# A change to a kernel

A Trainium2 kernel in raw Bass. Each change is traced through the code before it is run; then its result is given, and at the end why.

## The inputs

From the reference program:

~~~python
kernel_name = 'mk_vit_tower_d1_tok_img2048_r4_af148f'
~~~

The reference program's inputs, by name, type and shape:

~~~text
x: float32 [8, 256, 64, 2]
L0_tok_log_dt: float32 [256]
L0_tok_log_w_real: float32 [256, 64]
L0_tok_w_imag: float32 [256, 64]
L0_attn_w_q: float32 [512, 2048]
L0_attn_w_k: float32 [512, 512]
L0_attn_w_v: float32 [512, 512]
L0_attn_w_o: float32 [2048, 512]
L0_ffn_select_weight: float32 [8, 512, 8]
L0_ffn_select_mean_diff: float32 [8, 512]
L0_ffn_imp_center: float32 [8]
L0_ffn_imp_slope: float32 [8]
L0_ffn_lora_update: float32 [8, 512, 8]
L0_ffn_lora_degen: float32 [8, 512, 8]
L0_ffn_bias_w: float32 [8, 512]
L0_ffn_debias_w: float32 [8, 512]
~~~

## The kernel

This version passes the check below. Parts that the changes do not touch are left out, as marked.

~~~python
from contextlib import ExitStack
import numpy as np
import concourse.bass as bass
from concourse import mybir
F32 = mybir.dt.float32
F32R = mybir.dt.float32r
I32 = mybir.dt.int32
ALU = mybir.AluOpType
ACT = mybir.ActivationFunctionType
AX = mybir.AxisListType
P = 128
NB = 8
S = 256
# ... lines 14 to 18 left out
KC = D // P
TT = S // P
WC = HD + HD + QH * HD
NE, SE, HE = 8, 8, 8
FC = NE * SE + NE + NE * HE
MC = NE * HE + NE
LE = 8
TYPES = 3
# ... lines 27 to 32 stand in the diff
ROUND = 1.5 * 2.0 ** 23
C_COS, C_SIN, C_MASK, C_ID, C_L, C_RANK, C_ONES, C_QUARTER, C_POW = 0, 256, 512, 768, 896, 920, 928, 1056, 1057
C_ALL = 1059
def constants():
    inv = (1.0 / 10000.0 ** (np.arange(0, HD, 2) / HD)).astype(np.float32)
    ang = (np.arange(S, dtype=np.float32)[None, :] * np.concatenate([inv, inv])[:, None]).astype(np.float32)
    c = np.zeros((P, C_ALL), np.float32)
    c[:, C_COS:C_COS + S] = np.cos(ang.astype(np.float64))
    sign = np.where(np.arange(HD) < HD // 2, -1.0, 1.0)[:, None]
    c[:, C_SIN:C_SIN + S] = sign * np.sin(ang.astype(np.float64))
# ... lines 43 to 45 left out
    c[:, C_L:C_L + TYPES * LE] = np.concatenate([np.arange(8), 8 * np.arange(8), 64 * np.arange(8)])[None, :]
# ... lines 47 to 54 left out
def rope_view(j):
    if j == 0:
        return (lambda t: t[:, 0, :]), (lambda c: c), (lambda t: t[:, 0, :]), (lambda t: t[:, 0:S])
    h = slice(2 * j - 1, 2 * j + 1)
    return ((lambda t: t[:, h, :]), (lambda c: c.unsqueeze(1).to_broadcast([P, 2, S])), (lambda t: t[:, h, P:S]),
# ... lines 60 to 66 left out
def steps(engine, body):
    for g in range(NG):
        for lo, hi in RUNS[g]:
            if hi - lo == 1:
                body(g, lo, lo)
            else:
                with engine.Fori(lo, hi) as b:
                    body(g, b, lo)
# ... lines 75 to 84 left out
def tower(nc, mix_c, mix_s, log_dt, log_wr, w_im, w_qkv, w_o, w_gate, w_gmul, w_upd, centers, slopes, consts, out):
    x_dram = nc.dram_tensor("mixed", [S, NB, D], F32, kind="Internal").ap()
    top = ExitStack()
    with top:
        def sem(name):
            return top.enter_context(nc.semaphore(name))
        def sb(name, shape, dt=F32, stack=top):
            return stack.enter_context(nc.sbuf_tensor(name, shape, dt))
        banks = [top.enter_context(nc.psum_tensor(f"bank{k}", [P, 512], F32)) for k in range(4)]
        pair = top.enter_context(nc.psum_tensor("bank_pair", [P, 2, 512], F32))
# ... lines 95 to 100 stand in the diff
        raw = sb("raw", [P, 2, WC])
        cst = sb("cst", [P, C_ALL])
        cosT = cst[:, C_COS:C_COS + S]
        sinT = cst[:, C_SIN:C_SIN + S]
        mask = cst[:, C_MASK:C_MASK + 2 * P]
        ident = cst[:, C_ID:C_ID + P]
        ones = cst[:, C_ONES:C_ONES + P]
# ... lines 108 to 115 left out
        vtab = sb("vtab", [P, NQ, 2, 64], F32, mixer)
        vrot = sb("vrot", [P, NQ, 2, 64], F32, mixer)
        utab = sb("utab", [P, NQ, 2, 64], F32, mixer)
        ptab = sb("ptab", [P, NQ, 2, 64], F32, mixer)
        pa = sb("pa", [P, NQ, 2, 64], F32, mixer)
        pb = sb("pb", [P, NQ, 2, 64], F32, mixer)
        cre = sb("cre", [P, NQ, 64], F32, mixer)
        cim = sb("cim", [P, NQ, 2, 64], F32, mixer)
        early = ExitStack()
        mag = sb("mag", [P, TYPES, P, LE], F32, early)
        lg = sb("lg", [P, 2, P], F32, early)
# ... lines 127 to 130 left out
        ki = sb("ki", [P, 2, P], I32, early)
        early.close()
        bt = [sb(f"bt{k}", [P, 2, QH8, 64], F32, mixer) for k in range(2)]
        g1 = [sb(f"g1{k}", [P, 2, QH8, 64], F32, mixer) for k in range(2)]
        g2 = [sb(f"g2{k}", [P, 2, QH8, 64], F32, mixer) for k in range(2)]
        st = [sb(f"st{k}", [P, 2, QH8 // 2, 64], F32, mixer) for k in range(2)]
        raw_more = sb("raw_more", [P, 2, WC], F32, mixer)
        small = ExitStack()
        ang = sb("ang", [P, TYPES, P, LE], F32, small)
# ... lines 140 to 146 stand in the diff
        wim = sb("wim", [P, P], F32, scratch)
        rho = sb("rho", [P, P], F32, scratch)
        turn = sb("turn", [P, P], F32, scratch)
        em1 = sb("em1", [P, P], F32, scratch)
        sin1 = sb("sin1", [P, P], F32, scratch)
        cos1 = sb("cos1", [P, P], F32, scratch)
        half = sb("half", [P, P], F32, scratch)
        ar = sb("ar", [P, P], F32, scratch)
        ai = sb("ai", [P, P], F32, scratch)
        dr = sb("dr", [P, P], F32, scratch)
        ndr = sb("ndr", [P, P], F32, scratch)
        ndi = sb("ndi", [P, P], F32, scratch)
        nrm = sb("nrm", [P, P], F32, scratch)
        wsq = sb("wsq", [P, P], F32, scratch)
        t0 = sb("t0", [P, P], F32, scratch)
# ... lines 162 to 169 left out
        def carve(flat):
            views, at = {}, 0
            for name, shape in sizes.items():
                n = int(np.prod(shape))
                part = flat[:, at:at + n]
# ... lines 175 to 229 left out
            engine.wait_ge(w_lo, n + 1 - by_dve)
            if by_dve:
                engine.wait_ge(w_lo_dve, by_dve)
        def raw_turn(n):
            return sum(raw_slot(m) == raw_slot(n) for m in range(n + 1))
        cst_in, par_in, mix_in, gate_in = sem("cst_in"), sem("par_in"), sem("mix_in"), sem("gate_in")
        raw_in = [sem(f"raw_in{k}") for k in range(6)]
# ... lines 237 to 245 stand in the diff
            [sem("xd_out0"), sem("xd_out1")])
        x_first, x_second, x_third, x_rest = sem("x_first"), sem("x_second"), sem("x_third"), sem("x_rest")
        pw_done, cw_mm, cw_done = sem("pw_done"), sem("cw_mm"), sem("cw_done")
        ln_st, ln_var, ln_pool, ln_rstd, xn_ready = (
            sem("ln_stats"), sem("ln_var"), sem("ln_pool"), sem("ln_rstd"), sem("xn_ready"))
        xt_ready, xt_hi, xt_lo = sem("xt_ready"), sem("xt_hi_done"), sem("xt_lo_done")
        proj, swapped, kq_cos, rot_sin, kq_rot, kq_hi, kq_lo = (
            sem("proj_ready"), sem("swapped"), sem("kq_cos"), sem("rot_sin"), sem("kq_rotated"), sem("kq_hi_done"),
            sem("kq_lo_done"))
        s_ready, s_masked, p_exp, r_ready, p_norm = (
            sem("scores_ready"), sem("scores_masked"), sem("p_exp"), sem("rinv_ready"), sem("p_norm"))
        tr_ready, pt_hi, pt_lo = sem("tr_ready"), sem("pt_hi_done"), sem("pt_lo_done")
        vt_ready, v_hi, v_lo = sem("vt_ready"), sem("v_hi_done"), sem("v_lo_done")
        pv_ready, ot_hi, ot_lo = sem("pv_ready"), sem("ot_hi_done"), sem("ot_lo_done")
        o_ready, x_added = sem("o_ready"), sem("x_added")
        f_ready, f_read, gate, e_ready, m_ready = (
            sem("f_ready"), sem("f_read"), sem("gate_chain"), sem("gate_exp"), sem("m_ready"))
        xn_scaled, xn_added, x7_added = sem("xn_scaled"), sem("xn_added"), sem("last_xn_added")
        mt_ready, mt_done, d_ready, out_ready, stored = (
            sem("mt_ready"), sem("mt_done"), sem("d_ready"), sem("out_ready"), sem("stored"))
        block = top.enter_context(nc.Block())
        def wait_apart(engine, signal, value, slot):
            engine.wait_ge(signal, value)
            if signal in (ln_var, r_ready, gate):
                nc.gpsimd.tensor_tensor(spare[:, slot:slot + 1], cst[0:1, 0:1], cst[0:1, 0:1], ALU.add)
            else:
                nc.vector.tensor_copy(spare[:, slot:slot + 1], cst[0:1, 0:1])
        @block.sync
        def _(sp):
# ... lines 275 to 282 stand in the diff
                before = [m for m in range(n) if raw_slot(m) == raw_slot(n)]
                if before:
                    wait_split(sp, before[-1])
                elif n >= NCK:
                    sp.wait_ge(xt_ready, 2 * NB)
                src = w_qkv[g, k] if k < KC else w_o[g, k - KC]
                sp.dma_start(raw_chunk(n), src).then_inc(raw_in[raw_slot(n)], 16)
            for n in range(KC):
                load_raw(n)
            for hh in range(2):
                rows, cols = slice(hh * NS, (hh + 1) * NS), slice(hh * P, (hh + 1) * P)
                sp.dma_start(cre[rows].rearrange("p q e -> p (q e)"),
                             mix_c[0:NS, cols, :].rearrange("p h c -> p (h c)")).then_inc(mix_in, 16)
                for r in range(2):
                    sp.dma_start(cim[rows, :, r, :],
                                 mix_s[0:NS, cols, :].rearrange("p (q h) c -> p q (h c)", q=NQ)).then_inc(mix_in, 16)
            sp.dma_start(fw[:], w_gate).then_inc(gate_in, 16)
            sp.dma_start(dw[:], w_upd).then_inc(gate_in, 16)
            sp.dma_start(dbs[:], w_gmul).then_inc(gate_in, 16)
            sp.dma_start(ctr[:], centers.unsqueeze(0).to_broadcast([P, NE])).then_inc(gate_in, 16)
            sp.dma_start(slp[:], slopes.unsqueeze(0).to_broadcast([P, NE])).then_inc(gate_in, 16)
            rows = x_dram.rearrange("(hh q m t) c (a j) -> q hh (t c a) m j", hh=2, q=NQ, t=2, j=64)
            with sp.Fori(0, NQ // 2) as it:
                for s in range(2):
                    sp.wait_ge(evac, it * 2 + (s + 1))
                    for hh in range(2):
                        sp.dma_start(rows[it * 2 + s, hh], st[s][:, hh, :, :]).then_inc(xd_out[s], 16)
            for s in range(2):
                sp.wait_ge(xd_out[s], 16 * 2 * (NQ // 2))
            tokens_in = x_dram.rearrange("(t p) c d -> p t c d", t=TT)
            sp.dma_start(x[:, :, 0, :], tokens_in[:, :, 0, :]).then_inc(x_first, 16)
            sp.dma_start(x[:, :, 1, :], tokens_in[:, :, 1, :]).then_inc(x_second, 16)
            sp.dma_start(x[:, :, 2, :], tokens_in[:, :, 2, :]).then_inc(x_third, 16)
            load_raw(KC)
            load_raw(KC + 1)
            for t in range(TT):
                sp.dma_start(x[:, t, 3:NB, :], tokens_in[:, t, 3:NB, :]).then_inc(x_rest, 16)
            for n in range(KC + 2, NCK * NG):
                load_raw(n)
            with sp.Fori(0, NB) as bb:
                for t in range(TT):
                    sp.wait_ge(out_ready, bb * 2 + (t + 1))
                    sp.dma_start(out[bb, t * P:(t + 1) * P, :], x[:, t, bb, :]).then_inc(stored, 16)
            sp.wait_ge(stored, 16 * NB * TT)
        @block.gpsimd
        def _(pool):
            def split_lo(n):
                k = n % NCK
                pool.wait_ge(w_hi, n + 1)
                if k < KC:
                    hi, lo = wk[:, k, :], wl[:, k, :]
# ... lines 334 to 355 stand in the diff
                    grid(g2[s][:]),
                    cim[:, q].rearrange("p r (h c) -> p (r h) c", c=NB).unsqueeze(3).to_broadcast([P, 2 * QH8, NB, LE]),
                    pb[:, q].rearrange("p r (h a) -> p (r h) a", a=LE).unsqueeze(2).to_broadcast([P, 2 * QH8, NB, LE]),
                    ALU.mult)
                nc.gpsimd.tensor_tensor(
                    grid(g1[s][:, 1:2]),
# ... lines 362 to 375 stand in the diff
                with pool.Fori(hh * NQ // 4 or 1, (hh + 1) * NQ // 4) as it:
                    for s in range(2):
                        pool.wait_ge(mixed, it * 2 + (s - 1))
                        chunk(it * 2 + s, s)
            for n in range(KC):
                split_lo(n)
            pool.wait_ge(x_first, 16)
            def norm(m):
                rstd = norm_set(m)["rstd"]
                wait_apart(pool, ln_var, m + 1, 8)
                nc.gpsimd.tensor_scalar(rstd, norm_set(m)["mv"][:, :, 1], EPS, 1.0, ALU.add, ALU.mult).then_inc(ln_pool, 1)
                pool.wait_ge(ln_pool, m + 1)
                nc.gpsimd.tensor_tensor(rstd, rstd, cst[:, C_POW:C_POW + TT], ALU.pow).then_inc(ln_rstd, 1)
            def rotate(s, rests=True):
                for j in range(3):
                    view, table, _, _ = rope_view(j)
                    pool.wait_ge(swapped, s * 3 + (j + 1))
                    nc.gpsimd.tensor_tensor(view(sw), view(sw), table(sinT), ALU.mult).then_inc(rot_sin, 1)
                for j in range(3 if rests else 0):
                    _, _, part, flat = rope_view(j)
                    pool.wait_ge(kq_hi, s * 3 + (j + 1))
                    nc.gpsimd.tensor_tensor(flat(kl), part(kq), flat(kh).bitcast(F32), ALU.subtract).then_inc(kq_lo, 1)
# ... lines 398 to 403 left out
            def add_normed(bb):
# ... lines 405 to 410 left out
                for t in range(TT):
                    pool.wait_ge(xn_scaled, bb * 2 + (t + 1))
                    nc.gpsimd.tensor_tensor(x[:, t, bb, :], x[:, t, bb, :], normed[:, t, :], ALU.add).then_inc(xn_added, 1)
# ... lines 414 to 421 left out
            def step(g, b, at):
# ... lines 423 to 438 left out
            steps(pool, step)
# ... lines 440 to 442 left out
            add_normed(NB - 3)
            add_normed(NB - 2)
        @block.scalar
        def _(act):
            def split_hi(n):
                k = n % NCK
# ... lines 449 to 455 stand in the diff
            act.wait_ge(chain, CH_RHO)
            for k in range(TYPES):
# ... lines 458 to 469 stand in the diff
            nc.scalar.activation(half[:], ang[:, 0, :, 1], ACT.Sin, scale=TWO_PI / 2)
            nc.scalar.activation(cos1[:], rnd[:, 0, :, 1], ACT.Sin, scale=-TWO_PI,
# ... lines 472 to 477 stand in the diff
            def lefts(q, s):
                nc.scalar.activation(left[s].rearrange("p (r d e) -> p r d e", r=2, d=2),
                                     utab[:, q].unsqueeze(2).to_broadcast([P, 2, 2, 64]), ACT.Copy)
                nc.scalar.activation(left_c[s], cre[:, q, :], ACT.Copy).then_inc(left_ready, 1)
            def turn_p(k):
                qs = slice(k * HALF_Q, (k + 1) * HALF_Q)
                act.wait_ge(pa_done, 2 * k + 2)
                nc.scalar.activation(pb[:, qs, 0, :], pa[:, qs, 1, :], ACT.Copy)
                nc.scalar.activation(pb[:, qs, 1, :], pa[:, qs, 0, :], ACT.Copy, scale=-1.0).then_inc(pb_done, 1)
            def edge(q, s):
                grid = bt[s][:].rearrange("p r h (i j) -> p (r h) i j", i=LE)
                nc.scalar.activation(grid[:, :, 0, :], vtab[:, q].rearrange("p r (h j) -> p (r h) j", j=LE), ACT.Copy)
                nc.scalar.activation(grid[:, :, 1:LE, 0], utab[:, q].rearrange("p r (h i) -> p (r h) i", i=LE)[:, :, 1:LE],
                                     ACT.Copy).then_inc(edges, 1)
            def evacuate(n, s):
                for hh in range(2):
                    last = nc.scalar.activation(st[s][:, hh, :, :].rearrange("p m j -> p (m j)"),
                                                banks[2 * s + hh][:, 0:4 * 64], ACT.Copy)
                last.then_inc(evac, 1)
            act.wait_ge(u_done, 1)
            for s in range(2):
                edge(s, s)
            act.wait_ge(mix_in, 16 * 6)
            for s in range(2):
                lefts(s, s)
            turn_p(0)
            for s in range(2):
# ... lines 505 to 524 stand in the diff
                evacuate(NQ - 2 + s, s)
            act.wait_ge(cw_mm, 1)
            nc.scalar.activation(cw[:], banks[7][:, 0:FC], ACT.Copy).then_inc(cw_done, 1)
            def xt1(b):
                for q in range(2):
                    act.wait_ge(xt_ready, b * 2 + (q + 1))
                    nc.scalar.activation(xt_h[:, b, 2 * q:2 * q + 2, :].rearrange("p k s -> p (k s)"),
# ... lines 532 to 537 left out
            def swap(s, parts=range(3)):
                for j in parts:
                    view, _, _, _ = rope_view(j)
# ... lines 541 to 544 left out
                    src = banks[j][:, 0:S] if j == 0 else banks[j][:].rearrange("p (h s) -> p h s", h=2)
                    nc.scalar.activation(view(sw)[0:64], src[64:128], ACT.Copy)
                    last = nc.scalar.activation(view(sw)[64:128], src[0:64], ACT.Copy)
# ... lines 548 to 550 left out
            def round_kq(s):
                for j in range(3):
                    _, _, part, flat = rope_view(j)
# ... lines 554 to 556 left out
                    nc.scalar.activation(flat(kh), part(kq), ACT.Copy).then_inc(kq_hi, 1)
# ... lines 558 to 568 left out
            def gate_exp(bb):
                act.wait_ge(gate, bb * GATE + GATE_Z)
                z = norm_set(NB + bb)["z"]
                nc.scalar.activation(z, z, ACT.Exp, scale=-1.0).then_inc(e_ready, 1)
# ... lines 573 to 592 left out
            def step(g, b, at):
# ... lines 594 to 633 left out
        def _(dve):
            links = [0]
            def link(ins):
                links[0] += 1
                ins.then_inc(chain, 1)
                dve.wait_ge(chain, links[0])
            v = nc.vector
            def expm1_parts(xin, n):
                k, r, q, p2 = (t[:].rearrange("p a b -> p (a b)")[:, 0:n] for t in (kk, rr, qq, ki))
                link(v.tensor_scalar(xin, xin, -87.0, 88.0, ALU.max, ALU.min))
                link(v.tensor_scalar(k, xin, 1.4426950408889634, ROUND, ALU.mult, ALU.add))
                link(v.tensor_scalar(k, k, ROUND, None, ALU.subtract))
                link(v.scalar_tensor_tensor(r, k, -0.693359375, xin, ALU.mult, ALU.add))
                link(v.scalar_tensor_tensor(r, k, 2.12194440e-4, r, ALU.mult, ALU.add))
                link(v.tensor_scalar(q, r, 1.0 / 5040, None, ALU.mult))
                for c in (1.0 / 720, 1.0 / 120, 1.0 / 24, 1.0 / 6, 0.5, 1.0):
                    link(v.scalar_tensor_tensor(q, q, c, r, ALU.add, ALU.mult))
                link(v.tensor_scalar(p2, k, 127.0, 8388608.0, ALU.add, ALU.mult))
                return q, p2.bitcast(F32)
            dve.wait_ge(par_in, 64)
            flat = lg[:].rearrange("p a b -> p (a b)")
            q, p2 = expm1_parts(flat, 2 * P)
            exf = ex[:].rearrange("p a b -> p (a b)")
            link(v.tensor_tensor(exf, q, p2, ALU.mult))
            link(v.tensor_tensor(exf, exf, p2, ALU.add))
            dt, mw = ex[:, 0, :], ex[:, 1, :]
            link(v.scalar_tensor_tensor(rho[:], mw, -1.0, dt, ALU.mult, ALU.mult))
# ... lines 661 to 683 stand in the diff
            link(v.reciprocal(nrm[:], nrm[:]))
            q, p2 = expm1_parts(t0[:], P)
            link(v.tensor_tensor(em1[:], q, p2, ALU.mult))
            link(v.scalar_tensor_tensor(em1[:], p2, -1.0, em1[:], ALU.add, ALU.add))
            def times_mag(tab, k):
                m = mag[:, k].rearrange("p (q h) e -> p q (h e)", q=NQ).unsqueeze(2).to_broadcast([P, NQ, 2, 64])
                return v.tensor_tensor(tab[:], tab[:], m, ALU.mult)
# ... lines 691 to 698 stand in the diff
            link(v.scalar_tensor_tensor(ar[:], t1[:], -2.0, ar[:], ALU.mult, ALU.add))
            v.tensor_tensor(dr[:], ai[:], wim[:], ALU.mult)
            v.tensor_tensor(t1[:], ar[:], mw, ALU.mult)
            v.tensor_tensor(ndi[:], ai[:], mw, ALU.mult)
# ... lines 703 to 713 stand in the diff
                return bt[s][:].rearrange("p r h (i j) -> p (r h) i j", i=LE)[:, :, 1:LE, 1:LE]
            def grid_b(s, q, n):
                def spread(col):
                    return left[s][:, col:col + 128].rearrange("p (h i) -> p h i", i=LE)[:, :, 1:LE].unsqueeze(
                        3).to_broadcast(inner)
                def row(t):
                    return t[:, q].rearrange("p r (h j) -> p (r h) j", j=LE)[:, :, 1:LE].unsqueeze(2).to_broadcast(inner)
                dve.wait_ge(left_ready, n + 1)
                v.tensor_tensor(inside(s), spread(0), row(vtab), ALU.mult)
                if not isinstance(n, int) or n:
                    dve.wait_ge(b_ready, n)
                v.tensor_tensor(tmp_grid, spread(128), row(vrot), ALU.mult).then_inc(t2_done, 1)
            def grid_g(s, q):
                shape = [P, QH8, NB, LE]
                v.tensor_tensor(g1[s][:, 0].rearrange("p h (c a) -> p h c a", c=NB),
                                left_c[s].rearrange("p (h c) -> p h c", c=NB).unsqueeze(3).to_broadcast(shape),
                                pa[:, q, 0].rearrange("p (h a) -> p h a", a=LE).unsqueeze(2).to_broadcast(shape),
                                ALU.mult).then_inc(g1_ready, 1)
            def sum_b(s, n):
# ... lines 733 to 748 stand in the diff
                        grid_g(s, it * 2 + s)
                        sum_b(s, it * 2 + s)
            dve.wait_ge(gate_in, 80)
            for k in range(KC):
                sel = fw[:, k, 0:NE * SE].rearrange("p (n s) -> p n s", n=NE)
                mean = fw[:, k, NE * SE:NE * SE + NE]
                upd = fw[:, k, NE * SE + NE:FC].rearrange("p (n h) -> p n h", n=NE)
                row = pw[:, k, 0:FC]
                v.tensor_tensor(row[:, 0:64].rearrange("p (n s) -> p n s", n=NE), sel,
                                mean.unsqueeze(2).to_broadcast([P, NE, SE]), ALU.mult)
                v.tensor_tensor(row[:, 64:72], mean, mean, ALU.mult)
                v.tensor_tensor(row[:, 72:FC].rearrange("p (n h) -> p n h", n=NE), upd,
                                dbs[:, k, :].unsqueeze(2).to_broadcast([P, NE, HE]), ALU.mult).then_inc(pw_done, 1)
            dve.wait_ge(x_first, 16)
            def norm_stats(src, m):
                for t in range(TT):
                    v.bn_stats(stats[:, t, :], src(t)).then_inc(ln_st, 1)
# ... lines 766 to 769 left out
            def norm_apply(src, m, second=False):
# ... lines 771 to 784 left out
            def xt_rest(b):
                for q in range(2):
                    dve.wait_ge(xt_hi, b * 2 + (q + 1))
                    v.tensor_tensor(xt_l[:, b, 2 * q:2 * q + 2, :].rearrange("p k s -> p (k s)"), banks[5 + q][:],
                                    xt_h[:, b, 2 * q:2 * q + 2, :].rearrange("p k s -> p (k s)").bitcast(F32),
                                    ALU.subtract).then_inc(xt_lo, 1)
            def rope(s, j):
                view, table, _, _ = rope_view(j)
                src = banks[j][:, 0:S] if j == 0 else banks[j][:].rearrange("p (h s) -> p h s", h=2)
                dve.wait_ge(swapped, s * 3 + (j + 1))
                v.tensor_tensor(view(kq), src, table(cosT), ALU.mult).then_inc(kq_cos, 1)
            def rope_add(s, j):
                view, _, _, _ = rope_view(j)
                dve.wait_ge(rot_sin, s * 3 + (j + 1))
                dve.wait_ge(kq_cos, s * 3 + (j + 1))
                v.tensor_tensor(view(kq), view(kq), view(sw), ALU.add).then_inc(kq_rot, 1)
            def v_rest(s):
                dve.wait_ge(v_hi, s + 1)
                v.tensor_tensor(vl[:].rearrange("p t d -> p (t d)"), banks[2][:, 0:S],
                                vh[:].rearrange("p t d -> p (t d)").bitcast(F32), ALU.subtract).then_inc(v_lo, 1)
# ... lines 805 to 817 left out
            for j in range(3):
                _, _, part, flat = rope_view(j)
                dve.wait_ge(kq_hi, j + 1)
                v.tensor_tensor(flat(kl), part(kq), flat(kh).bitcast(F32), ALU.subtract).then_inc(kq_lo, 1)
            dve.wait_ge(x_third, 16)
            norm_stats(tokens(2), 2)
            def add_output(i, b, tiles=range(TT)):
                for t in tiles:
                    dve.wait_ge(o_ready, i * 2 + (t + 1))
                    v.tensor_tensor(x[:, t, b, :], banks[3 + t][:], x[:, t, b, :], ALU.add).then_inc(x_added, 1)
            def gate_read(bb, bank=0):
# ... lines 829 to 835 left out
                v.tensor_tensor(mem["gm"], f[:, :, 72:FC], cw[:, 72:FC].unsqueeze(1).to_broadcast([P, TT, 64]),
                                ALU.subtract).then_inc(f_read, 1)
            def gate_link(bb, n):
                def then(ins):
                    n[0] += 1
                    ins.then_inc(gate, 1)
# ... lines 842 to 859 left out
            def gates(bb):
# ... lines 861 to 875 left out
                v.tensor_tensor(mm[:, :, 0:64].rearrange("p t (n h) -> p t n h", n=NE),
                                mem["gm"].rearrange("p t (n h) -> p t n h", n=NE),
                                onehot.unsqueeze(3).to_broadcast([P, TT, NE, HE]), ALU.mult).then_inc(m_ready, 1)
                assert n[0] == GATE, n
            def finish(bb, first_bank=5):
# ... lines 881 to 885 left out
                for t in range(TT):
                    dve.wait_ge(d_ready, bb * 2 + (t + 1))
                    v.scalar_tensor_tensor(x[:, t, bb, :], banks[first_bank + t][:], mem["best"][:, t:t + 1],
                                           x[:, t, bb, :], ALU.mult, ALU.add).then_inc(out_ready, 1)
            def attn_rest(i, j):
                dve.wait_ge(ot_hi, i * 2 + (j + 1))
                hs = slice(2 * j, 2 * j + 2)
                v.tensor_tensor(otl[:, hs, :].rearrange("p h s -> p (h s)"), banks[j][:],
                                oth[:, hs, :].rearrange("p h s -> p (h s)").bitcast(F32),
                                ALU.subtract).then_inc(ot_lo, 1)
            def masked_scores(i, first=False):
                for j in range(QH):
                    wait_apart(dve, s_ready, i * 4 + (j + 1), j)
                    for t, cols, m in ((0, slice(0, P), mask[:, P:2 * P]), (1, slice(P, 3 * P), mask)):
                        n = 2 * j + t
                        last = v.tensor_tensor_reduce(out=sm[:, j, cols], in0=banks[3 + j][:, cols], in1=m,
                                                      scale=-SCALE, scalar=3.0e38, op0=ALU.add, op1=ALU.min,
# ... lines 903 to 912 left out
            def probs_rest(i):
                for j in range(3):
                    dve.wait_ge(pt_hi, i * 3 + (j + 1))
                    v.tensor_tensor(ptl[:, j, :], banks[5 + j][:], pth[:, j, :].bitcast(F32),
                                    ALU.subtract).then_inc(pt_lo, 1)
            def step(g, b, at):
# ... lines 919 to 947 left out
                if not (g == 0 and at == 0):
                    add_output(i - 1, (b - 1) if at else NB - 1, (0,))
                    if g < NG - 1 and at == NB - 2:
                        n = (g + 1) * NCK + KC - 1
                        dve.wait_ge(w_hi, n + 1)
                        v.tensor_tensor(wl[:, KC - 1, :], raw_chunk(n), wk[:, KC - 1, :].bitcast(F32),
                                        ALU.subtract).then_inc(w_lo_dve, 1)
# ... lines 955 to 986 left out
            for t in range(TT):
                v.scalar_tensor_tensor(x[:, t, NB - 1, :], mem["xn"][:, t, :], mem["one_minus"][:, t:t + 1],
                                       x[:, t, NB - 1, :], ALU.mult, ALU.add).then_inc(x7_added, 1)
# ... lines 990 to 993 left out
        def _(pe):
            mmul = nc.tensor.matmul
# ... lines 996 to 1002 left out
            def chunk(s):
                for m in range(QH8 // 2):
                    for k, (g, r) in enumerate(((g1, 0), (g1, 1), (g2, 0), (g2, 1))):
                        for t in range(2):
                            for hh in range(2):
                                rows = slice(hh * NS, (hh + 1) * NS)
                                last = mmul(banks[2 * s + hh][t * 64:(t + 1) * 64, m * 64:(m + 1) * 64],
                                            g[s][rows, r, 2 * m + t, :], bt[s][rows, r, 2 * m + t, :],
                                            start=m == 0 and k == 0, stop=m == QH8 // 2 - 1 and k == 3,
                                            skip_group_check=True)
                last.then_inc(mixed, 1)
            def lead(s):
                pair = lambda t: t[s][0:NS, 0, 0:2, :].rearrange("p h e -> p (h e)")
                mmul(banks[2 * s][:, 4 * P - 2:4 * P], pair(g1), pair(bt)[:, 0:2], start=True, stop=True, skip_group_check=True)
            for s in range(2):
                pe.wait_ge(b_ready, s + 1)
                pe.wait_ge(edges, s + 1)
                pe.wait_ge(g1_ready, s + 1)
                pe.wait_ge(g2_ready, s + 1)
                chunk(s)
            with pe.Fori(1, NQ // 2) as it:
                for s in range(2):
                    pe.wait_ge(b_ready, it * 2 + (s + 1))
                    pe.wait_ge(edges, it * 2 + (s + 1))
                    pe.wait_ge(g1_ready, it * 2 + (s + 1))
                    pe.wait_ge(g2_ready, it * 2 + (s + 1))
                    pe.wait_ge(evac, it * 2 + (s - 1))
                    lead(s)
                    chunk(s)
            pe.wait_ge(pw_done, KC)
# ... lines 1033 to 1038 stand in the diff
                    for k in range(2):
                        for t in range(TT):
                            col = (2 * q + k) * P
                            last = nc.tensor.transpose(banks[first_bank + q][:, k * S + t * P:k * S + (t + 1) * P],
                                                       normed[:, t, col:col + P], ident)
                    last.then_inc(xt_ready, 1)
            def project(s, b, first, after_kv, before_last):
                def parts(c):
                    cols = slice(c * HD, (c + 1) * HD)
# ... lines 1048 to 1063 left out
            def transpose_v(s):
                pe.wait_ge(swapped, s * 3 + 3)
                pe.wait_ge(kq_cos, s * 3 + 3)
                for t in range(TT):
                    last = nc.tensor.transpose(banks[2][:, t * P:(t + 1) * P], vt[:, t * P:(t + 1) * P], ident)
                last.then_inc(vt_ready, 1)
            def gate_product(bb, bank=0):
                for t in range(TT):
                    for k in range(KC):
                        last = mmul(banks[bank][:, t * S:t * S + FC], xnt[:, k, t * P:(t + 1) * P], fw[:, k, :],
                                    start=k == 0, stop=k == KC - 1)
                last.then_inc(f_ready, 1)
            def update_rows(bb):
                pe.wait_ge(m_ready, bb + 1)
                for t in range(TT):
                    last = nc.tensor.transpose(banks[7][0:MC, t * P:(t + 1) * P], norm_set(NB + bb)["mm"][:, t, :], ident)
                last.then_inc(mt_ready, 1)
            def update_product(bb, first_bank=5):
                pe.wait_ge(mt_done, bb + 1)
                for t in range(TT):
                    mmul(banks[first_bank + t][:], mt[:, t * P:(t + 1) * P], dw[:], start=True, stop=True).then_inc(d_ready, 1)
            def out_product(i):
                for t in range(TT):
                    parts = [(oth[:, h, t * P:(t + 1) * P], otl[:, h, t * P:(t + 1) * P], woh[:, h, :], wol[:, h, :])
                             for h in range(QH)]
                    split_product(banks[3 + t][:], parts).then_inc(o_ready, 1)
            pe.wait_ge(cst_in, 16)
            def first_tokens(b):
                pe.wait_ge(xn_ready, b + 1)
                if b:
# ... lines 1094 to 1099 stand in the diff
            transpose_v(0)
            def scores(i, g, at):
                pe.wait_ge(kq_lo, i * 3 + 2)
                for j in range(QH):
                    if j == 0 and (g or at > 1):
                        pe.wait_ge(x_added, i * 2 - 2)
                    if j == 2:
# ... lines 1107 to 1112 left out
                    mmul(bank[:, 0:P], kq[:, 1 + j, 0:P], kq[:, 0, 0:P], start=True, stop=True, skip_group_check=True)
                    qs = slice(S + j * P, S + (j + 1) * P)
                    split_product(bank[:, P:3 * P], [(kh[:, qs], kl[:, qs], kh[:, 0:S], kl[:, 0:S])]).then_inc(s_ready, 1)
            def transpose_probs(i):
                for j in range(2):
                    pe.wait_ge(p_norm, i * 4 + (2 * j + 2))
                    for h in range(2):
                        for t in range(2):
                            last = nc.tensor.transpose(banks[5 + j][:, h * S + t * P:h * S + (t + 1) * P],
                                                       sm[:, 2 * j + h, t * P:(t + 1) * P], ident)
                    last.then_inc(tr_ready, 1)
                for h in range(QH):
                    last = nc.tensor.transpose(banks[7][:, h * P:(h + 1) * P], sm[:, h, 2 * P:3 * P], ident)
# ... lines 1126 to 1136 left out
            def step(g, b, at):
# ... lines 1138 to 1259 left out
~~~

## The check

Each version is built for the chip and then run in the instruction-level simulator with its race detector on. The run must end, and the outputs must be finite and agree with the reference within bounds. A version can fail by a data race, a semaphore race, a deadlock, NaN or inf, wrong values, a read of memory that it has not written, or a refusal by the build. The simulator fills memory that was never written with NaN and refuses most reads of bytes that still belong to an earlier tile. The race detector takes semaphore waits and drains, with what follows from them, as order. Queue order serves between TensorE's matmuls and transposes, except in the row-tile case below; on another engine it does not order a compute instruction's write after an earlier compute instruction's read, whatever the distance. It also counts as data races, when nothing orders them, two engines on one PSUM bank and 32-partition quadrant, reads included; two matmuls from different row tiles of one tiling mode into one bank and quadrant; and two Pool instructions in which different Q7 cores both read or both write the same 16 partitions, the cores being counted from each operand's start partition. A wait on an engine's compute instruction covers its earlier compute instructions. Most reads of SBUF or PSUM bytes last written under another tensor's name are refused, padding included.

## Change 1, to the kernel above

~~~diff
--- before.py
+++ after.py
@@ -27,6 +27,7 @@
 NQ = 16
 QH8 = P // NQ
 HALF_Q = NQ // 2
+TURN_AT = 3
 EPS = 1e-5
 SCALE = float(HD) ** -0.5
 MASKED = -1e30
@@ -95,6 +96,7 @@
         banks += [pair[:, k, :] for k in range(2)]
         banks += [top.enter_context(nc.psum_tensor(f"bank{k}", [P, 512], F32)) for k in range(6, 8)]
         tmp = pair[:].rearrange("p r e -> p (r e)")
+        d_rest = [tmp[:, 1024 - (k + 1) * 64:1024 - k * 64] for k in range(3)]
         x = sb("x", [P, TT, NB, D])
         wk = sb("w_hi", [P, KC, WC], F32R)
         wl = sb("w_lo", [P, KC, WC], F32R)
@@ -140,7 +142,7 @@
         rnd = sb("rnd", [P, TYPES, P, LE], F32, small)
         small.close()
         prods = ExitStack()
-        pq = [sb(f"pq{k}", [P, HALF_Q, 64], F32, prods) for k in range(4)]
+        pq = [sb(f"pq{k}", [P, HALF_Q, 64], F32, prods) for k in range(2)]
         prods.close()
         scratch = ExitStack()
         hold = [sb(f"hold{k}", [P, TYPES, P, LE], F32, scratch) for k in range(2)]
@@ -237,9 +239,9 @@
         w_hi, w_lo, w_lo_dve = sem("w_hi_done"), sem("w_lo_done"), sem("w_lo_dve_done")
         chain = sem("dve_chain")
         mag_ready, ang_ready, trig_ready = sem("mag_ready"), sem("angles_ready"), sem("trig_ready")
-        v_done, u_done, rot_done = sem("v_table"), sem("u_table"), sem("rotated_v")
-        d_poles, p_mag, p_prod, pa_done, pb_done = (
-            sem("d_of_poles"), sem("p_times_mag"), sem("p_products"), sem("pa_ready"), sem("pb_ready"))
+        abs_done, v_done, u_done, rot_done = sem("abs_done"), sem("v_table"), sem("u_table"), sem("rotated_v")
+        p_mag, p_prod, pa_done, pb_done = (
+            sem("p_times_mag"), sem("p_products"), sem("pa_ready"), sem("pb_ready"))
         left_ready, t2_done = sem("left_ready"), sem("t2_done")
         b_ready, edges, g1_ready, g2_ready, mixed, evac, xd_out = (
             sem("b_ready"), sem("b_edges"), sem("g1_ready"), sem("g2_ready"), sem("mixed_ready"), sem("evacuated"),
@@ -275,8 +277,6 @@
             for hh in range(2):
                 sp.dma_start(lg[hh * NS:(hh + 1) * NS, 0, :],
                              log_dt[hh * P:(hh + 1) * P].unsqueeze(0).to_broadcast([NS, P])).then_inc(par_in, 16)
-            sp.dma_start(lg[:, 1, :], log_wr).then_inc(par_in, 16)
-            sp.dma_start(wim[:], w_im).then_inc(par_in, 16)
             sp.dma_start(cst[:], consts).then_inc(cst_in, 16)
             def load_raw(n):
                 g, k = divmod(n, NCK)
@@ -334,22 +334,6 @@
                 else:
                     hi, lo = woh[:, k - KC, :], wol[:, k - KC, :]
                 nc.gpsimd.tensor_tensor(lo, raw_chunk(n), hi.bitcast(F32), ALU.subtract).then_inc(w_lo, 1)
-            def per_pole(t, half_q):
-                return t[:, half_q * HALF_Q * QH8:(half_q + 1) * HALF_Q * QH8].rearrange(
-                    "p (q h) -> p q h", q=HALF_Q).unsqueeze(3).to_broadcast([P, HALF_Q, QH8, LE])
-            def p_times_d(k):
-                qs = slice(k * HALF_Q, (k + 1) * HALF_Q)
-                re, im = (ptab[:, qs, r, :].rearrange("p q (h e) -> p q h e", h=QH8) for r in range(2))
-                grid = lambda t: t[:].rearrange("p q (h e) -> p q h e", h=QH8)
-                if k:
-                    pool.wait_ge(pa_done, 2 * k)
-                nc.gpsimd.tensor_tensor(grid(pq[0]), re, per_pole(dr, k), ALU.mult).then_inc(p_prod, 1)
-                nc.gpsimd.tensor_tensor(grid(pq[1]), im, per_pole(ndi, k), ALU.mult).then_inc(p_prod, 1)
-                nc.gpsimd.tensor_tensor(grid(pq[2]), re, per_pole(ndi, k), ALU.mult).then_inc(p_prod, 1)
-                nc.gpsimd.tensor_tensor(grid(pq[3]), im, per_pole(ndr, k), ALU.mult).then_inc(p_prod, 1)
-                pool.wait_ge(p_prod, 4 * k + 4)
-                nc.gpsimd.tensor_tensor(pa[:, qs, 0, :], pq[0][:], pq[1][:], ALU.add).then_inc(pa_done, 1)
-                nc.gpsimd.tensor_tensor(pa[:, qs, 1, :], pq[2][:], pq[3][:], ALU.add).then_inc(pa_done, 1)
             def chunk(q, s):
                 grid = lambda t: t.rearrange("p r h (c a) -> p (r h) c a", c=NB)
                 nc.gpsimd.tensor_tensor(
@@ -362,14 +346,10 @@
                     cre[:, q].rearrange("p (h c) -> p h c", c=NB).unsqueeze(3).to_broadcast([P, QH8, NB, LE]),
                     pa[:, q, 1].rearrange("p (h a) -> p h a", a=LE).unsqueeze(2).to_broadcast([P, QH8, NB, LE]),
                     ALU.mult).then_inc(g2_ready, 1)
-            pool.wait_ge(p_mag, 1)
-            pool.wait_ge(d_poles, 3)
-            p_times_d(0)
             pool.wait_ge(mix_in, 16 * 6)
             pool.wait_ge(pb_done, 1)
             for s in range(2):
                 chunk(s, s)
-            p_times_d(1)
             for hh in range(2):
                 if hh:
                     pool.wait_ge(pb_done, 2)
@@ -449,7 +429,9 @@
                 act.wait_ge(raw_in[raw_slot(n)], 16 * raw_turn(n))
                 dst = wk[:, k, :] if k < KC else woh[:, k - KC, :]
                 nc.scalar.activation(dst, raw_chunk(n), ACT.Copy).then_inc(w_hi, 1)
-            for n in range(KC):
+            nc.scalar.dma_start(lg[:, 1, :], log_wr).then_inc(par_in, 16)
+            nc.scalar.dma_start(wim[:], w_im).then_inc(par_in, 16)
+            for n in range(2):
                 split_hi(n)
             TWO_PI = 6.283185
             levels = [e * LE ** k for k in range(TYPES) for e in range(LE)]
@@ -458,12 +440,15 @@
                 for e in range(LE):
                     last = nc.scalar.activation(mag[:, k, :, e], rho[:], ACT.Exp, scale=float(levels[k * LE + e]))
                 last.then_inc(mag_ready, 1)
+            UNIT = [TWO_PI * LE ** k for k in range(TYPES)]
             def trig(k, dst):
-                act.wait_ge(ang_ready, 1 if k < 2 else 2)
+                act.wait_ge(ang_ready, k + 1)
                 f = ang[:, k].rearrange("p (q h) e -> p q (h e)", q=NQ)
                 a = rnd[:, k].rearrange("p (q h) e -> p q (h e)", q=NQ)
-                nc.scalar.activation(dst[:, :, 1, :], f, ACT.Sin, scale=TWO_PI)
-                nc.scalar.activation(dst[:, :, 0, :], a, ACT.Sin, scale=-TWO_PI,
+                nc.scalar.activation(dst[:, :, 1, :], f, ACT.Sin, scale=UNIT[k])
+                nc.scalar.activation(rnd[:, k], ang[:, k], ACT.Abs).then_inc(abs_done, 1)
+                act.wait_ge(abs_done, k + 1)
+                nc.scalar.activation(dst[:, :, 0, :], a, ACT.Sin, scale=-UNIT[k],
                                      bias=cst[:, C_QUARTER:C_QUARTER + 1]).then_inc(trig_ready, 1)
             trig(0, vtab)
             nc.scalar.activation(sin1[:], ang[:, 0, :, 1], ACT.Sin, scale=TWO_PI)
@@ -472,6 +457,8 @@
                                  bias=cst[:, C_QUARTER:C_QUARTER + 1]).then_inc(trig_ready, 1)
             trig(1, utab)
             trig(2, ptab)
+            for n in range(2, KC):
+                split_hi(n)
             act.wait_ge(v_done, 1)
             nc.scalar.activation(vrot[:, :, 0, :], vtab[:, :, 1, :], ACT.Copy, scale=-1.0)
             nc.scalar.activation(vrot[:, :, 1, :], vtab[:, :, 0, :], ACT.Copy).then_inc(rot_done, 1)
@@ -505,20 +492,21 @@
                 act.wait_ge(b_ready, s + 1)
                 act.wait_ge(g1_ready, s + 1)
                 lefts(2 + s, s)
-            turn_p(1)
-            for s in range(2):
                 act.wait_ge(mixed, s + 1)
                 edge(2 + s, s)
                 evacuate(s, s)
-            with act.Fori(1, NQ // 2 - 1) as it:
-                for s in range(2):
-                    act.wait_ge(b_ready, it * 2 + (s + 1))
-                    act.wait_ge(g1_ready, it * 2 + (s + 1))
-                    lefts(it * 2 + (s + 2), s)
-                    act.wait_ge(mixed, it * 2 + (s + 1))
-                    edge(it * 2 + (s + 2), s)
-                    act.wait_ge(xd_out[s], it * 32)
-                    evacuate(it * 2 + s, s)
+            for lo, hi in ((1, TURN_AT), (TURN_AT, NQ // 2 - 1)):
+                if lo == TURN_AT:
+                    turn_p(1)
+                with act.Fori(lo, hi) as it:
+                    for s in range(2):
+                        act.wait_ge(b_ready, it * 2 + (s + 1))
+                        act.wait_ge(g1_ready, it * 2 + (s + 1))
+                        lefts(it * 2 + (s + 2), s)
+                        act.wait_ge(mixed, it * 2 + (s + 1))
+                        edge(it * 2 + (s + 2), s)
+                        act.wait_ge(xd_out[s], it * 32)
+                        evacuate(it * 2 + s, s)
             for s in range(2):
                 act.wait_ge(mixed, NQ - 1 + s)
                 act.wait_ge(xd_out[s], (NQ // 2 - 1) * 32)
@@ -661,23 +649,20 @@
             assert links[0] == CH_RHO, links
             link(v.tensor_tensor(turn[:], wim[:], dt, ALU.mult))
             link(v.tensor_scalar(turn[:], turn[:], 0.15915494309189535, None, ALU.mult))
-            def angles(ks):
-                n = ks.stop - ks.start
-                lv = cst[:, C_L + ks.start * LE:C_L + ks.stop * LE].rearrange("p (k e) -> p k e", k=n)
-                dst, whole = ang[:, ks], rnd[:, ks]
-                flat = lambda t: t.rearrange("p k h e -> p (k h e)")
-                for k in range(n):
-                    ins = v.tensor_tensor(dst[:, k], turn[:].unsqueeze(2).to_broadcast([P, P, LE]),
-                                          lv[:, k].unsqueeze(1).to_broadcast([P, P, LE]), ALU.mult)
-                link(ins)
-                link(v.tensor_scalar(flat(whole), flat(dst), ROUND, ROUND, ALU.add, ALU.subtract))
-                link(v.tensor_tensor(flat(dst), flat(dst), flat(whole), ALU.subtract))
-                link(v.tensor_scalar(flat(whole).bitcast(I32), flat(dst).bitcast(I32), 0x7FFFFFFF, None, ALU.bitwise_and))
+            flat = lambda t: t.rearrange("p h e -> p (h e)")
+            def reduce_angles(k, src):
+                step = ROUND / LE ** k
+                link(v.tensor_scalar(flat(rnd[:, k]), flat(src), step, step, ALU.add, ALU.subtract))
+                v.tensor_tensor(flat(ang[:, k]), flat(src), flat(rnd[:, k]), ALU.subtract).then_inc(ang_ready, 1)
+                dve.wait_ge(ang_ready, k + 1)
             dve.wait_ge(cst_in, 16)
-            angles(slice(0, 2))
-            v.tensor_copy(t0[:], rho[:]).then_inc(ang_ready, 1)
-            angles(slice(2, 3))
-            v.tensor_tensor(nrm[:], mw, mw, ALU.mult).then_inc(ang_ready, 1)
+            lv = cst[:, C_L:C_L + LE]
+            link(v.tensor_tensor(ang[:, 0], turn[:].unsqueeze(2).to_broadcast([P, P, LE]),
+                                 lv.unsqueeze(1).to_broadcast([P, P, LE]), ALU.mult))
+            for k in range(TYPES):
+                reduce_angles(k, ang[:, max(k - 1, 0)])
+            v.tensor_copy(t0[:], rho[:])
+            v.tensor_tensor(nrm[:], mw, mw, ALU.mult)
             link(v.tensor_tensor(wsq[:], wim[:], wim[:], ALU.mult))
             link(v.tensor_tensor(nrm[:], nrm[:], wsq[:], ALU.add))
             link(v.tensor_scalar(nrm[:], nrm[:], 0.5, None, ALU.mult))
@@ -691,8 +676,7 @@
             dve.wait_ge(mag_ready, 3)
             dve.wait_ge(trig_ready, 1)
             times_mag(vtab, 0).then_inc(v_done, 1)
-            dve.wait_ge(trig_ready, 3)
-            times_mag(utab, 1).then_inc(u_done, 1)
+            dve.wait_ge(trig_ready, 2)
             link(v.tensor_tensor(t1[:], half[:], half[:], ALU.mult))
             v.scalar_tensor_tensor(ai[:], em1[:], 1.0, sin1[:], ALU.add, ALU.mult)
             link(v.tensor_tensor(ar[:], em1[:], cos1[:], ALU.mult))
@@ -703,11 +687,34 @@
             link(v.tensor_tensor(t2[:], ar[:], wim[:], ALU.mult))
             v.tensor_tensor(dr[:], dr[:], t1[:], ALU.subtract)
             link(v.tensor_tensor(ndi[:], ndi[:], t2[:], ALU.add))
-            v.tensor_tensor(ndi[:], ndi[:], nrm[:], ALU.mult).then_inc(d_poles, 1)
-            v.scalar_tensor_tensor(ndr[:], dr[:], -1.0, nrm[:], ALU.mult, ALU.mult).then_inc(d_poles, 1)
-            v.tensor_tensor(dr[:], dr[:], nrm[:], ALU.mult).then_inc(d_poles, 1)
+            v.tensor_tensor(ndi[:], ndi[:], nrm[:], ALU.mult)
+            v.scalar_tensor_tensor(ndr[:], dr[:], -1.0, nrm[:], ALU.mult, ALU.mult)
+            link(v.tensor_tensor(dr[:], dr[:], nrm[:], ALU.mult))
+            rest = slice(HALF_Q * QH8, P)
+            for k, d in enumerate((dr, ndi, ndr)):
+                last = v.tensor_copy(d_rest[k], d[:, rest])
+            link(last)
+            dve.wait_ge(trig_ready, 3)
+            times_mag(utab, 1).then_inc(u_done, 1)
             dve.wait_ge(trig_ready, 4)
             times_mag(ptab, 2).then_inc(p_mag, 1)
+            def p_times_d(k):
+                qs = slice(k * HALF_Q, (k + 1) * HALF_Q)
+                grid = lambda t: t.rearrange("p q (h e) -> p q h e", h=QH8)
+                spread = lambda t: t.rearrange("p (q h) -> p q h", q=HALF_Q).unsqueeze(3).to_broadcast(
+                    [P, HALF_Q, QH8, LE])
+                re, im = grid(ptab[:, qs, 0, :]), grid(ptab[:, qs, 1, :])
+                d_re, nd_im, nd_re = d_rest if k else [d[:, 0:HALF_Q * QH8] for d in (dr, ndi, ndr)]
+                other = banks[4].rearrange("p (q e) -> p q e", q=HALF_Q)
+                for r, (a, b) in enumerate(((d_re, nd_im), (nd_im, nd_re))):
+                    v.tensor_tensor(grid(pq[r][:]), re, spread(a), ALU.mult)
+                    v.tensor_tensor(grid(other), im, spread(b), ALU.mult).then_inc(p_prod, 1)
+                    dve.wait_ge(p_prod, 2 * k + r + 1)
+                    v.tensor_tensor(pa[:, qs, r, :], other, pq[r][:], ALU.add).then_inc(pa_done, 1)
+                    if r == 0:
+                        dve.wait_ge(pa_done, 2 * k + 1)
+            dve.wait_ge(p_mag, 1)
+            p_times_d(0)
             inner = [P, 2 * QH8, LE - 1, LE - 1]
             tmp_grid = tmp[:, 0:2 * QH8 * (LE - 1) ** 2].rearrange("p (h i j) -> p h i j", i=LE - 1, j=LE - 1)
             def inside(s):
@@ -733,16 +740,18 @@
                 dve.wait_ge(t2_done, n + 1)
                 v.tensor_tensor(inside(s), tmp_grid, inside(s), ALU.add).then_inc(b_ready, 1)
             dve.wait_ge(rot_done, 1)
+            dve.wait_ge(pa_done, 2)
             for s in range(2):
                 grid_b(s, s, s)
                 sum_b(s, s)
-            dve.wait_ge(pa_done, 2)
             for s in range(2):
                 grid_g(s, s)
-            for hh in range(2):
-                if hh:
+            for lo, hi in ((1, TURN_AT), (TURN_AT, NQ // 2)):
+                if lo == TURN_AT:
+                    dve.wait_ge(b_ready, 2 * TURN_AT)
+                    p_times_d(1)
                     dve.wait_ge(pa_done, 4)
-                with dve.Fori(hh * NQ // 4 or 1, (hh + 1) * NQ // 4) as it:
+                with dve.Fori(lo, hi) as it:
                     for s in range(2):
                         dve.wait_ge(mixed, it * 2 + (s - 1))
                         grid_b(s, it * 2 + s, it * 2 + s)
@@ -1033,6 +1042,11 @@
             for k in range(KC):
                 last = mmul(banks[7][:, 0:FC], ones[:], pw[:, k, 0:FC], start=k == 0, stop=k == KC - 1)
             last.then_inc(cw_mm, 1)
+            def keep_warm(count):
+                for _ in range(count):
+                    mmul(banks[0][:], ident, cst[:, 0:512], start=True, stop=True)
+            pe.wait_ge(evac, NQ)
+            keep_warm(5)
             def transpose_tokens(m, first_bank=5):
                 normed = norm_set(m)["xn"]
                 for q in range(2):
@@ -1094,6 +1108,7 @@
                     pe.wait_ge(xt_lo, 2 * b)
                 transpose_tokens(b)
             first_tokens(0)
+            keep_warm(1)
             wait_split(pe, KC - 1)
             pe.wait_ge(xt_lo, 2)
             project(0, 0, True, lambda: None, lambda: first_tokens(1))
~~~

### Trace

1. Hunks in order.
   - TURN_AT=3.
   - `d_rest`: three 64-column slices of `tmp` (PSUM pair).
   - `pq` goes from 4 to 2.
   - `d_poles` goes, `abs_done` comes.
   - Two parameter DMAs move from SP to ACT.
   - Pool loses `p_times_d` and its waits on `p_mag`, `d_poles`, `p_prod`.
   - ACT: `split_hi` is split 2+2, `Abs` is added, Sin scales become `UNIT[k]`, and the loop is cut at 3 with `turn_p(1)` between the parts.
   - DVE: angles are reduced successively, `d_rest` is copied, `p_times_d` runs there through `banks[4]`, and its loop is cut at 3.
   - PE: `keep_warm` into bank 0.

2. `d_rest` placement. k=0,1,2 gives `tmp` columns 960:1024, 896:960, 832:896, all in bank 5. `tmp_grid` takes 2*8*49=784 columns, 0..783. `other = banks[4]` is pair[:,0], columns 0..511. Neither touches 832 and up. `rest` is 64:128, so the copies are 64 wide. PE's mixing uses banks 0..3, ACT evacuates 0..3, and `lead` writes banks 0 and 2. Banks 4 and 5 therefore belong to DVE alone in this phase.

3. `pq` space. `ang` is 3*1024 floats and `pq` now 2*512 floats at the same start, so it covers exactly `ang[:,0]`. Could ACT still be reading `ang[:,0]`? The trig increments are trig(0)=1, cos1=2, trig(1)=3, trig(2)=4. DVE passes `dve.wait_ge(trig_ready, 4)` before `p_times_d(0)`, so every ACT read is over. Each `pq[r]` is written before its own read. The two `hold` tensors still span `ang` and `rnd`, so `wim` and the rest do not move. Lines 162-169 and 175-229 are left out, and what else may lie there is not guessed.

4. Parameter DMAs. SP posts 2*16 and ACT 2*16 on `par_in`. `dve.wait_ge(par_in, 64)` is the full sum, so no partial count can satisfy it. ACT issues them before its first wait, and ACT can issue a hardware-generated DMA.

5. Angles. Is the mathematics the same? For k=0, `ang` = e*turn minus its nearest integer. For k=1 the magic number ROUND/8 rounds to multiples of 1/8, leaving |ang| ≤ 1/16, with scale 2π*8. For k=2 the step is 1/64, with scale 2π*64. Since fl(turn*8e)=8*fl(turn*e), these are the old angles scaled by a power of two. The Sin arguments stay within 6.283185/2, and the cosine arguments lie between -π/2 and π/2. `half`, `sin1` and `cos1` use level 0 with the unchanged scale.

6. Angle ordering. DVE's `rnd` write is linked, and the `ang` write raises `ang_ready` to k+1, waited for by DVE and ACT. ACT then writes `rnd[:, k]` with Abs, after DVE's last read of it. DVE's next round writes `rnd[:, k+1]` and only reads `ang[:, k]`, as ACT does. `abs_done` reaches 1,2,3 and is waited for before the cosine; `cos1` follows that wait. `t0` and the first `nrm` have no link of their own, but the `wsq` link follows them and covers both.

7. The d values. `trig_ready` ≥ 2 comes with `cos1`, which follows `sin1` and `half`. The final `link(... dr ...)` covers `ndi` and `ndr`, and `link(last)` covers the three copies. The `ndr` instruction reads `dr` and the next one overwrites it with no wait. That pair is textually the old one less its increments, which nothing waited for between them, so the change adds no new hazard there. It stays a small doubt.

8. `p_times_d(0)` by hand.
   - r=0: write `pq[0]`, write bank 4, `p_prod`=1, wait 1, add, `pa_done`=1, wait 1.
   - r=1: `pq[1]`, bank 4 again (its reader has finished), `p_prod`=2, wait 2, `pa_done`=2.
   - k=1 gives `p_prod` 3 and 4, `pa_done` 3 and 4, with waits 3, 3, 4.

   Operands: `re`/`im` in SBUF times d in SBUF (k=0) or in PSUM (k=1); then `other` in PSUM plus `pq` in SBUF. No instruction has two PSUM inputs, and the PSUM writes are fp32. Shapes are [P,8,8,8] and [P,8,64], 512 elements each.

9. Bank 4 against `tmp_grid`. Before `grid_b(0)` DVE waits for `pa_done` 2. Before `p_times_d(1)` it waits for `b_ready` 6, so `sum_b` for n=0..5 has read the grid. Then `dve.wait_ge(pa_done, 4)` precedes n=6. All write-after-read pairs there are closed.

10. Removed Pool waits. Pool writes `g1[0]`, which may overlie `mag`'s level 2. Is the read by `times_mag(ptab, 2)` still ordered? `pb_done` 1 comes from ACT after `pa_done` 2, from DVE after its wait on `p_mag`. That chain also covers `mw` and the d chain. `cre` and `cim` are covered by `mix_in` 96. ACT's `edge` writes to `bt` follow `u_done`, which follows the readers of `mag` levels 0 and 1.

11. ACT opening. s=0: `b_ready` 1 and `g1_ready` 1 need `left_ready` up to 2, already given. `mixed` 1 needs `g2_ready` 1, which needs `pb_done` 1, given by the earlier `turn_p(0)`. Edge 2 and evacuate 0 then let PE pass `evac` 1 at it=1. s=1 is alike.

12. The cut. ACT runs it=1,2 (evacuates 2..5, prepares lefts and edges up to 7), then `turn_p(1)` waits for `pa_done` 4. DVE reaches `p_times_d(1)` after its own n=5 and needs nothing from `turn_p(1)`. Pool runs n=2..7 on q<8, then waits for `pb_done` 2. DVE's it=3 uses q=6,7. The halves of `pa` and `pb` being written (q≥8) are disjoint from those being read. ACT's second part is it=3..6, so 6..13 are evacuated and 14,15 come after. No cycle appears.

13. Moved `split_hi`. `w_hi` is still raised in order 0..3, and Pool's `split_lo` follows its mixing loops. None of the trigs waits for `w_hi`.

14. `keep_warm`. `evac` 16 means all reads of banks 0..3 are done. ACT's `cw_mm` wait comes after its evacuations, so there is no cycle. `cst` was awaited by DVE before anything that raised `b_ready`, which PE waits for. The output is 128x512 fp32, one bank. The later single call again writes bank 0 before `project`, in TensorE order, and no printed reader stands between them.

15. Weighing. No certain fault was found. The riskiest new access is DVE's `banks[4]` scratch over `tmp_grid`, closed by `dve.wait_ge(pa_done, 2)` after the first half and by `dve.wait_ge(b_ready, 2 * TURN_AT)` and `dve.wait_ge(pa_done, 4)` around the second. Residual doubts are the unprinted layout around `pq` and the old `dr` pair. The forecast is a pass.

Verdict before the run: it passes the check (chance of passing: 86 in 100).

### Result

The version passed the check. It also gave the right result on a Trainium2 chip.

## Why change 1 passed

A near version failed with a data race:

~~~text
RaceCondition: Single-core race (core 0)
READ(cst) without proper synchronization with prior op WRITE(cst) that updates cst_in to 16, but this READ only waited on cst_in >= 0. The prior op is SDMA packets on HWDGE queue of SP (qSPDynamicHW) engines 0,1,2,3,4,5,6,7,8,9,10,11,12,13,14,15 (#2 on engine 0).
Prior Instruction I-54 :  SP DMACopy out=[dt.float32@cst_set:[[1059, 128], [1, 1059]]] in=[dt.float32@in_consts_set:[[1059, 128], [1, 1059]]] queue=qSPDynamicHW mode=Copy oob_is_err=True cce_op=AluOpType.bypass single_packet=False ant_dge_precooked=True  update:S[cst_in]+=16
[cut]
~~~

From that version to this one:

~~~diff
--- before.py
+++ after.py
@@ -656,4 +656,5 @@
                 v.tensor_tensor(flat(ang[:, k]), flat(src), flat(rnd[:, k]), ALU.subtract).then_inc(ang_ready, 1)
                 dve.wait_ge(ang_ready, k + 1)
+            dve.wait_ge(cst_in, 16)
             lv = cst[:, C_L:C_L + LE]
             link(v.tensor_tensor(ang[:, 0], turn[:].unsqueeze(2).to_broadcast([P, P, LE]),
@@ -740,8 +741,8 @@
                 v.tensor_tensor(inside(s), tmp_grid, inside(s), ALU.add).then_inc(b_ready, 1)
             dve.wait_ge(rot_done, 1)
+            dve.wait_ge(pa_done, 2)
             for s in range(2):
                 grid_b(s, s, s)
                 sum_b(s, s)
-            dve.wait_ge(pa_done, 2)
             for s in range(2):
                 grid_g(s, s)
~~~

The new DVE code shares PSUM. `other = banks[4]` is the first 512 columns of `tmp`, and `tmp_grid` covers columns 0 to 783. The second add in `p_times_d(0)` reads `other`; `grid_b` for n=0 then overwrites it. By the checker's stated rule, DVE queue order does not order a write after an earlier read. `dve.wait_ge(rot_done, 1)` and `left_ready` 1 do not follow from that add, so the moved `dve.wait_ge(pa_done, 2)` is what closes the pair. Before the second half, `dve.wait_ge(b_ready, 2 * TURN_AT)` and `dve.wait_ge(pa_done, 4)` do the same.

The near version's message reports another fault: a read of `cst` that "only waited on cst_in >= 0" after SP's DMA. The reader is not printed; likely it is the DVE multiply by `lv`. `par_in` 64 says nothing about that DMA, and the Trainium skill's DMA page makes the completion semaphore at its full count the proof of landing. This version has `dve.wait_ge(cst_in, 16)` before `lv`. ACT's bias reads inherit it through `ang_ready`, and PE's `keep_warm(5)` inherits it through `b_ready`. That the old place of the `pa_done` wait would race by itself was not run.

The trace in hindsight. The forecast was right. Step 9 decided the PSUM side: `pa_done` 2 before `grid_b(0)`, then `b_ready` 6 and `pa_done` 4 around the second half. Step 14 holds the line that the near version lacked: `cst` "was awaited by DVE before anything that raised `b_ready`". It did not apply that wait to the `lv` read itself.

Step 3 left the layout in left-out lines open. Step 10 said "may overlie" without a count: `bt` takes 2*1024 floats, so `g1[0]` does sit on `mag` level 2, and its ordering chain stands. The pass settles both, and the `dr` doubt of step 7, for the checker.

To carry over. When a computation moves to another engine and borrows scratch that aliases a later buffer, find the wait between its last read and the first overwrite. When the code that loads or first uses a constant table is rewritten, find the full-count wait on that table's own DMA semaphore, and see which other engines inherit it.
